# A change to a kernel

A Trainium2 kernel in Tile for eight cores. Each change is traced through the code before it is run; then its result is given, and at the end why.

## The inputs

From the reference program:

~~~python
kernel_name = 'mk_xattn_ffn_d1_seqx_r4_e6dd6f'
~~~

The reference program's inputs, by name, type and shape, before any split over the cores:

~~~text
x: bfloat16 [32, 128, 512]
ctx_2048: bfloat16 [32, 128, 512]
mask_Bx1xSxS_fk0: bfloat16 [32, 1, 128, 128]
L0_xattn_Wq: bfloat16 [512, 512]
L0_xattn_Wk: bfloat16 [512, 512]
L0_xattn_Wv: bfloat16 [512, 512]
L0_xattn_Wo: bfloat16 [512, 512]
L0_xattn_gate: bfloat16 [1, 32, 1, 1]
L0_ffn_router_w: bfloat16 [8, 512]
L0_ffn_w1: bfloat16 [8, 704, 512]
L0_ffn_w2: bfloat16 [8, 512, 352]
~~~

## The kernel

This version passes the check below. Parts that the changes do not touch are left out, as marked.

~~~python
import numpy as np
import ml_dtypes
from contextlib import ExitStack
from concourse import mybir
import concourse.bass as bass
from concourse.replica_groups import get_cc_xor_peer_info
BF = mybir.dt.bfloat16
F32 = mybir.dt.float32
F16 = mybir.dt.float16
ACT = mybir.ActivationFunctionType
ALU = mybir.AluOpType
AX = mybir.AxisListType
ENG = mybir.EngineType
ALLE = (ENG.PE, ENG.Activation, ENG.DVE, ENG.Pool, ENG.SP)
# ... lines 15 to 20 stand in the diff
def input_shard_spec():
    return {
        "x": (ALLC, None, None),
# ... lines 24 to 28 left out
def _consts():
# ... lines 30 to 34 left out
    rope = np.stack([cos * 0.25, sin * 0.25, cos, sin], 1).astype(np.float32)
    ident = np.eye(128, dtype=np.float32)
# ... lines 37 to 45 left out
def kernel(tc, ins, outs):
# ... lines 47 to 54 left out
    with ExitStack() as es:
        P1 = es.enter_context(tc.sbuf_pool(name="const", bufs=1))
        W3 = es.enter_context(tc.sbuf_pool(name="work3", bufs=3))
        ea = ExitStack()
        PA = ea.enter_context(tc.sbuf_pool(name="attn", bufs=1))
        WK = ea.enter_context(tc.sbuf_pool(name="work", bufs=2))
        WT = ea.enter_context(tc.sbuf_pool(name="workt", bufs=3))
        ew = ExitStack()
        PSU = es.enter_context(tc.psum_pool(name="psu", bufs=6))
        PSO = es.enter_context(tc.psum_pool(name="pso", bufs=2))
# ... lines 65 to 68 left out
        def pmb():
            return PSU.tile([128, 1024], BF, name="pmb", tag="u")
        xs = PA.tile([128, 4, 512], BF, name="xs")
        cs = PA.tile([128, 4, 512], BF, name="cs")
        wq = PA.tile([128, 4, 512], BF, name="wq")
        wk = PA.tile([128, 4, 512], BF, name="wk")
        wv = PA.tile([128, 4, 512], BF, name="wv")
        wo = PA.tile([128, 4, 512], BF, name="wo")
        ident = P1.tile([128, 128], BF, name="ident")
        gt = PA.tile([128, 32], BF, name="gt")
        rope = PA.tile([128, 4, 16], F32, name="rope")
        ms = PA.tile([128, 4, 128], BF, name="ms")
        PW = ew.enter_context(tc.sbuf_pool(name="wts", bufs=1))
        w1 = PW.tile([128, 6, 512], BF, name="w1")
        w2 = PW.tile([128, 4, 352], BF, name="w2")
# ... lines 84 to 86 left out
        tri, iota, tri8 = cst[:, 0:128], cst[:, 128:256], cst[:, 256:320]
# ... lines 88 to 90 left out
        rw = PW.tile([8, 512], BF, name="rw")
# ... lines 92 to 117 left out
        NB = 3
        QA, KA, AKA, VA, AVA = [], [], [], [], []
# ... lines 120 to 122 left out
        for i in range(NB):
            if i < 2:
                eng = (nc.vector, nc.gpsimd)[i]
# ... lines 126 to 135 left out
            av = PA.tile([128, 32, 17], BF, name=f"ava{i}")
            nc.gpsimd.memset(av[:, :, 16:17], 1.0)
            VA.append(v); AVA.append(av)
        x2 = P1.tile([128, 4, 512], F32, name="x2")
# ... lines 140 to 145 left out
        yd = nc.dram_tensor("yd", [NBLK * 128, 512], BF)
        negM = PA.tile([128, 4], F32, name="negM")
        mk = PA.tile([128, 4], BF, name="mk")
        badall = PA.tile([128, 8, 1], F32, name="badall")
        rcs = PA.tile([128, 4, 4, 2, 8], F32, name="rcs")
        fl = PA.tile([128, 4, 2], F32, name="fl")
        bad = PA.tile([128, 1], F32, name="bad")
        def rstd(mv, n):
            v = WK.tile([128, n], F32, name=f"rv{n}")
            y = WK.tile([128, n], F32, name=f"ry{n}")
            nc.gpsimd.tensor_scalar(v[:], mv[:, :, 1], 1e-5, None, ALU.add)
            nc.gpsimd.tensor_tensor(y[:], v[:], nhalf[:, 0:n], ALU.pow)
            return y
        def stats(mv, i, src):
            st = WK.tile([128, 6], F32, name="st")
            nc.vector.bn_stats(st[:], src)
# ... lines 162 to 190 stand in the diff
            t1 = WK.tile([128, 32, 16], BF, name="t1")
            t2 = WK.tile([128, 32, 16], BF, name="t2")
            for hf in range(2):
                nc.gpsimd.tensor_tensor(
                    t2[:, :, hf * 8 : hf * 8 + 8], qs[:, :, (1 - hf) * 8 : (1 - hf) * 8 + 8],
# ... lines 196 to 384 stand in the diff
            if b >= NT:
                cf = WK.tile([128, 8], F32, name="cf")
                cw = WK.tile([128, 8], BF, name="cw")
                nc.vector.tensor_scalar(cf[:], OH[:, 0, b, :], CW[:, b, 0:1], None, ALU.mult)
                nc.vector.scalar_tensor_tensor(cw[:], OH[:, 1, b, :], CW[:, b, 1:2], cf[:], ALU.mult, ALU.add)
# ... lines 390 to 416 stand in the diff
        def weights():
# ... lines 418 to 424 stand in the diff
                c = 0
                for g in range(2):
# ... lines 427 to 457 stand in the diff
        I32, U32 = mybir.dt.int32, mybir.dt.uint32
        regs = []
# ... lines 460 to 466 stand in the diff
                for u in range(t):
# ... lines 468 to 473 stand in the diff
            nb = PM.tile([128, 1, 8], F32, name="nb", bufs=1)
            nc.vector.tensor_scalar(nb[:, 0, :], tot, 0.5, None, ALU.is_gt)
            g = PM.tile([128, NT, 8], F32, name="g", bufs=1)
            nc.vector.tensor_scalar(g[:], rk, 127.5, None, ALU.is_gt)
            for k in range(1, NT):
                nc.vector.scalar_tensor_tensor(nb[:, 0, :], tot, 128.0 * k + 0.5, nb[:, 0, :], ALU.is_gt, ALU.add)
            bp = PM.tile([128, 2, NT, 8], F32, name="bp", bufs=1)
            for k in range(2, NT):
                nc.vector.scalar_tensor_tensor(g[:], rk, 128.0 * k - 0.5, g[:], ALU.is_gt, ALU.add)
            nc.vector.scalar_tensor_tensor(bp[:, 1, :, :], g[:], -128.0, rk, ALU.mult, ALU.add)
            st8 = PM.tile([128, 8, 8], F32, name="st8", bufs=1)
            nc.vector.tensor_tensor(st8[:], nb[:].broadcast_to([128, 8, 8]), tri8.rearrange("p (a b) -> p a b", a=8), ALU.mult)
# ... lines 486 to 517 stand in the diff
                X[i] = PM.tile([128, 512], BF, name="xr", bufs=4)
            nc.gpsimd.indirect_dma_start(out=X[i][:], out_offset=None, in_=h2d[:, :],
                                         in_offset=bass.IndirectOffsetOnAxis(ap=idx[:, i : i + 1], axis=0))
        def block1(XT, G, i):
            wb = every[:, bass.ds(regs[i], 1), :]
# ... lines 523 to 531 left out
            G[i] = PM.tile([128, 352], BF, name="ga", bufs=3)
            nc.vector.scalar_tensor_tensor(G[i][:], tg[:], 0.5, pu[:, :352], ALU.mult, ALU.mult)
        def gtrans(G, j):
            pt = pmb()
# ... lines 536 to 541 left out
        def block2(gT, j):
# ... lines 543 to 547 left out
            nc.scalar.copy(y[:], p[:])
            nc.sync.dma_start(yd[j * 128 : j * 128 + 128, :], y[:])
        def blocks(i0, i1, depth=4, X=None):
            X, XT, G = {} if X is None else X, {}, {}
            def tx(i):
# ... lines 553 to 565 stand in the diff
                j = i - 2
                if j >= i0:
                    gT = gtrans(G, j)
                if i < i1:
                    block1(XT, G, i)
                if j >= i0:
                    block2(gT, j)
        def loadregs():
            _, regs[:] = nc.values_load_multi_w_load_instructions(
                ei[0:1, 0:NBLK], engines=(ENG.PE,), min_val=0, max_val=7, skip_runtime_bounds_check_because="clamped to 0..7")
        def extra():
            used = nc.values_load(ei[0:1, NBLK : NBLK + 1], engines=ALLE, min_val=0, max_val=NBLK,
# ... lines 578 to 586 stand in the diff
                ys[t, c] = yc = PM.tile([128, 512], BF, name="xr", bufs=4)
                nc.gpsimd.indirect_dma_start(out=yc[:], out_offset=None, in_=yd[:, :],
                                             in_offset=bass.IndirectOffsetOnAxis(ap=SL[:, c, t : t + 1], axis=0))
            def add(t):
                for c in range(2):
                    o = x2[:, t, :] if c == 0 else ov[:, t, :]
                    nc.vector.scalar_tensor_tensor(o, ys[t, c][:], CW[:, t, c : c + 1], x2[:, t, :], ALU.mult, ALU.add)
# ... lines 594 to 615 stand in the diff
                        for k in range(4):
                            nc.tensor.matmul(pg[:n, q * 128 : q * 128 + 128], ew1[:, k, q * 352 + o : q * 352 + o + n], xx[:, k, :],
                                             start=(k == 0), stop=(k == 3), skip_group_check=True)
                    th = W3.tile([128, 128], BF, name="thd")
                    nc.scalar.activation(th[:n, :], pg[:n, 0:128], ACT.Tanh, scale=0.5)
# ... lines 621 to 630 stand in the diff
                    for m, (o, n) in enumerate(MT):
                        nc.tensor.matmul(p[:, :w], acts[:n, e * 3 + m, :], ew2[:n, m, i * w : i * w + w],
# ... lines 633 to 638 stand in the diff
            cT = WK.tile([128, 4, 128], BF, name="cT")
            KT = WT.tile([128, 2, 8, 128], BF, name="KT")
            QT = WK.tile([128, 8, 128], BF, name="QT")
            QT2 = WT.tile([128, 8, 128], BF, name="QT2")
            cb = WK.tile([128, 512], BF, name="h2")
            nc.sync.dma_start(cb[:], ctx[b, :, :])
            transpose4(hT[:], hs[:, b, :], "act")
            transpose4(cT[:], cb, "act")
            for dst, c in ((Q, 0), (K, 2)):
                t1, t2 = rope_mul(proj(hT, wq if c == 0 else wk), c, c + 1)
                nc.vector.tensor_tensor(dst[:, :, 0:16], t1[:], t2[:], ALU.add)
# ... lines 650 to 658 stand in the diff
                    for j in range(4):
                        t = sc()
                        tv = t[:].rearrange("p (a k) -> p a k", a=4)
                        if s == 0:
                            nc.tensor.matmul(tv, ident[:], ms[:, b : b + 1, :].broadcast_to([128, 4, 128]), start=True, stop=False, skip_group_check=True)
# ... lines 664 to 667 left out
            nc.vector.tensor_scalar(m[:], m[:], -1.0, None, ALU.mult)
            pc = WK.tile([128, 2, 32], BF, name="pc")
            for i in range(3):
                nc.vector.tensor_copy(pc[:], m[:])
# ... lines 672 to 678 stand in the diff
                O = Ot[:, :272].rearrange("p (s h d) -> p s h d", s=2, d=17)
                for s in range(2):
                    for k in range(2):
                        j = j2 + k
# ... lines 683 to 686 left out
                        for a in range(4):
                            nc.tensor.matmul(t[:, a * 128 : a * 128 + 128], KT[32 * j : 32 * j + 32, s, g4 + a, :], QT2[32 * j : 32 * j + 32, g4 + a, :],
                                             start=(s == 1), stop=True, skip_group_check=True)
                        pT = W3.tile([128, 4, 128], BF, name="pT", bufs=4)
                        nc.scalar.activation(pT[:].rearrange("p a k -> p (a k)"), t[:], ACT.Exp)
                        for a in range(4):
                            nc.tensor.matmul(O[:, s, a * 2 + k, :], pT[:, a, :], (V, AV)[s][:, (g4 + a) * 4 + j, :], start=True, stop=True, skip_group_check=True)
                rg = WK.tile([128, 2, 8], F32, name="rg")
                nc.vector.reciprocal(rg[:], O[:, :, :, 16])
                nc.vector.tensor_tensor(rg[:], rg[:], gts[:, u], ALU.mult)
                o1 = WK.tile([128, 2, 8, 16], F32, name="o1")
                nc.vector.tensor_tensor(o1[:], O[:, :, :, 0:16], rg[:].unsqueeze(3).broadcast_to([128, 2, 8, 16]), ALU.mult)
                ov_ = att4[:, b].rearrange("p (g j d) -> p g j d", j=4, d=16)[:, g4 : g4 + 4, j2 : j2 + 2, :]
                of = o1[:].rearrange("p s (a k) d -> p s a k d", k=2)
# ... lines 701 to 710 stand in the diff
            flags["bi"] = bi = PM.tile([1, 1], I32, name="bi", bufs=1)
            nc.vector.tensor_copy(bi[:], p[0:1, 0:1])
        def fallback():
            flag = nc.values_load(flags["bi"][0:1, 0:1], engines=ALLE, min_val=0, max_val=65535,
                                  skip_runtime_bounds_check_because="a count of at most 8 * 128 * 12 rows")
            with tc.If(flag > 0):
# ... lines 717 to 724 left out
                for b in range(4):
                    drain(tail(b))
                drain(dispatch())
                loadregs()
                drain(blocks(0, NBLK))
                drain(combine(6, again))
                for e in range(0, 8, 4):
# ... lines 732 to 740 stand in the diff
        acts = PM.tile([128, 24, 128], BF, name="acts", bufs=1)
        idx = PM.tile([128, NBLK], U32, name="ix", bufs=1)
        ei = PM.tile([1, NBLK + 1], I32, name="ei", bufs=1)
        SL = PM.tile([128, 2, NT], U32, name="sl", bufs=1)
        X0 = {}
        full = [nc.dram_tensor(f"full{t}", [8, 128, 512], BF)[:, :, :] for t in range(4)]
# ... lines 747 to 763 stand in the diff
    nc = tc.nc
    cols = slice(c0, c0 + w)
    src = ov[:, t, cols]
    for arm in tc.SwitchCoreId([ENG.Pool, ENG.SP], n=128):
        r = arm.logical % 8
        if r != 0:
            pi = get_cc_xor_peer_info(arm.logical, r, node_id_4=arm.node_id_4)
            cc.remote_dma(full[t][r, :, cols], src, remote_sem=cc.sems[ch], pid=pi.peer_pid,
                          routing_id=pi.peer_routing_id, dma_engine_mask=pi.peer_dma_mask)
        else:
            if ch == 1:
                cc.wait_entry_barrier(synchronizes=full)
# ... lines 776 to 779 left out
            cc.wait_inc(cc.sems[ch], total, acquire=[full[t]])
            nc.sync.dma_start(outv[t, 0, :, cols], src)
            nc.sync.dma_start(outv[t, 1:8, :, cols], full[t][1:8, :, cols])
~~~

## The check

Each version is built for the chip and then run in the instruction-level simulator with its race detector on. The run must end, and the outputs must be finite and agree with the reference within bounds. A version can fail by a data race, a semaphore race, a deadlock, NaN or inf, wrong values, a read of memory that it has not written, or a refusal by the build. The simulator fills memory that was never written with NaN and refuses most reads of bytes that still belong to an earlier tile. Tile gives a tile its slot at its first write; tiles of one tag take their slots in the order in which the code first writes them, while other ready work may be reordered; a deadlock over slots is found when the kernel is built. The race detector takes semaphore waits and drains, with what follows from them, as order. Queue order serves between TensorE's matmuls and transposes, except in the row-tile case below; on another engine it does not order a compute instruction's write after an earlier compute instruction's read, whatever the distance. It also counts as data races, when nothing orders them, two engines on one PSUM bank and 32-partition quadrant, reads included; two matmuls from different row tiles of one tiling mode into one bank and quadrant; and two Pool instructions in which different Q7 cores both read or both write the same 16 partitions, the cores being counted from each operand's start partition. A wait on an engine's compute instruction covers its earlier compute instructions. Most reads of SBUF or PSUM bytes last written under another tensor's name are refused, padding included.

## Change 1, to the kernel above

~~~diff
--- before.py
+++ after.py
@@ -15,6 +15,13 @@
 NT = 3
 NBLK, NST = 13, 9
 SUM_HI, SUM_LO = 1e30, 1e-33
+ORDER = (
+    "c0c0n0n0c0n1k0n1k0k0v0m0m0k0c0c0q0k0c0c0k0k1q0k0c1k1r0c1r0q0k1c0v0r0k1r0c1n3c2q0q0c1r0k1r0c2m0q1n2w0q1s0c1k1w0s0v1a0k1v1"
+    "c1n2n3r1s0a0c1k2c1r1r1q1k2s0c2q1r1c2a0a0s0q1q2r1a0q2r1s0a0a0w0s0a0s1v2v2c2a0a1s0w0q2k2w0k2c2w0c3a0c3a0s1s1c3a0c3w0w0t0c2"
+    "k2k2k3q2a1k2q2k3t0a1s1c3c2a1k3s1r2c3r2t0w0a1k3t0a1w0s1r2r2w0a1q3w0t0q3s1k3a1s1r2w0k3a1a1w0t0t0a1r2k3a1s2s2v3r3a2w0r3v3s2"
+    "a2r3s2t1a2t1q3q3a2s2r3a2a2t1s2q3r3a2s2a2t1s2r3t0c3t1a2a2c3t1a2t1a2s3t2a3t2s3t2t0s3a3t2s3t1a3t2a3t2t2t1t0a3t1t2t2s3t2s3a3"
+    "d0a3d0s3a3d0a3s3a3a3d0d0a3d0t1t2t0"
+)
 GROUP = [list(range(8))]
 ALLC = ("core_a", "core_b", "hbm")
 MT = [(0, 128), (128, 128), (256, 96)]
@@ -162,29 +169,30 @@
             nc.vector.bn_aggr(mv[:, i, :], st[:])
         def norm(dst, src, mv, rs, i):
             nc.vector.tensor_scalar(dst, src, mv[:, i, 0:1], rs[:, i : i + 1], ALU.subtract, ALU.mult)
-        def transpose4(dst, src, eng):
-            pt = pmb()
-            for k in range(4):
-                nc.tensor.transpose(pt[:, k * 128 : k * 128 + 128], src[:, k * 128 : k * 128 + 128], ident[:])
-            v = pt[:, :512].rearrange("p (k t) -> p k t", k=4)
+        def copy(dst, v, eng):
             if eng == "act":
                 nc.scalar.copy(dst, v)
             else:
                 nc.vector.tensor_copy(dst, v)
+        def turn4(src):
+            pt = pmb()
+            for k in range(4):
+                nc.tensor.transpose(pt[:, k * 128 : k * 128 + 128], src[:, k * 128 : k * 128 + 128], ident[:])
+            return pt[:, :512].rearrange("p (k t) -> p k t", k=4)
+        def turn8(src):
+            pt = pmb()
+            for g in range(8):
+                nc.tensor.transpose(pt[:, g * 128 : g * 128 + 128], src[:, g * 4 : g * 4 + 4, :].rearrange("p a b -> p (a b)"), ident[:])
+            return pt[:].rearrange("p (g t) -> p g t", t=128)
+        def transpose4(dst, src, eng):
+            copy(dst, turn4(src), eng)
         def proj(xT, w):
             p = pm()
             for k in range(4):
                 nc.tensor.matmul(p[:], xT[:, k, :], w[:, k, :], start=(k == 0), stop=(k == 3))
             return p
-        def transposeG(dst, src, g0, g1, eng):
-            pt = pmb()
-            for g in range(g0, g1):
-                nc.tensor.transpose(pt[:, (g - g0) * 128 : (g - g0) * 128 + 128], src[:, g * 4 : g * 4 + 4, :].rearrange("p a b -> p (a b)"), ident[:])
-            v = pt[:, : (g1 - g0) * 128].rearrange("p (g t) -> p g t", t=128)
-            if eng == "act":
-                nc.scalar.copy(dst, v)
-            else:
-                nc.vector.tensor_copy(dst, v)
+        def transpose8(dst, src, eng):
+            copy(dst, turn8(src), eng)
         def rope_mul(p, c, s):
             qs = WK.tile([128, 32, 16], BF, name="qs")
             nc.scalar.copy(qs[:].rearrange("p h d -> p (h d)"), p[:])
@@ -196,189 +204,183 @@
                     rope[:, s : s + 1, hf * 8 : hf * 8 + 8].broadcast_to([128, 32, 8]), ALU.mult)
             nc.gpsimd.tensor_tensor(t1[:], qs[:], rope[:, c : c + 1, :].broadcast_to([128, 32, 16]), ALU.mult)
             return t1, t2
-        def masks():
-            pt = pmb()
-            for b in range(4):
-                nc.tensor.transpose(pt[:, b * 128 : b * 128 + 128], ms[:, b, :], ident[:])
-            nc.vector.tensor_reduce(mk[:], pt[:, :512].rearrange("p (b q) -> p b q", b=4), AX.X, ALU.max)
-            nc.vector.tensor_reduce(negM[:], ms[:], AX.X, ALU.max)
-            nc.vector.tensor_scalar(negM[:], negM[:], -1.0, None, ALU.mult)
-            mn = WK.tile([128, 4], F32, name="mn")
-            nc.vector.tensor_reduce(mn[:], pt[:, :512].rearrange("p (b q) -> p b q", b=4), AX.X, ALU.min)
-            nc.vector.tensor_tensor(mn[:], mk[:], mn[:], ALU.is_gt)
-            nc.vector.tensor_reduce(bad[:], mn[:], AX.X, ALU.add)
         state = {}
         hs = PA.tile([128, 4, 512], BF, name="hs")
         def ln1(b):
-            yield [f"x{b}"], "D.7 G.7", []
             mv = WK.tile([128, 1, 2], F32, name="mv1")
             stats(mv, 0, xs[:, b, :])
             rs = rstd(mv, 1)
-            yield [], "D.32", [f"hs{b}"]
+            yield
             norm(hs[:, b, :], xs[:, b, :], mv, rs, 0)
-        def front(b):
-            i = b % NB
-            fe, FE = ("act", "A.5") if b < 1 else ("dve", "D.35")
-            f8, F8 = ("act", "A.95") if b < 1 else ("dve", "D.6")
-            yield [f"c{b}", f"fa{b - 2}", f"fb{b - 3}", f"bk{b - 3}"], "P.27 " + FE, []
-            Q, K, AK = QA[b % 2], KA[b % 2], AKA[b % 2]
-            hT = WK.tile([128, 4, 128], BF, name="hT")
-            cT = WK.tile([128, 4, 128], BF, name="cT")
-            KT = WT.tile([128, 2, 8, 128], BF, name="KT")
-            QT = WK.tile([128, 8, 128], BF, name="QT")
-            QT2 = WT.tile([128, 8, 128], BF, name="QT2")
-            state[b] = (KT, QT, QT2)
-            transpose4(cT[:], cs[:, b, :], fe)
-            yield [f"hs{b}"], "P.27 A.48", []
-            transpose4(hT[:], hs[:, b, :], "act")
-            yield ["wk"], "P1.05 A.48", []
-            p = proj(cT, wk)
-            nc.scalar.copy(AK[:, :, 0:16], p[:].rearrange("p (h d) -> p h d", d=16))
-            yield ["wq", "rope"], "P1.05 A.48 G2.4", [f"tq{b}"]
-            p = proj(hT, wq)
-            tq = rope_mul(p, 0, 1)
-            yield [], "P.53 " + F8, [f"kt1{b}"]
-            transposeG(KT[:, 1, :, :], AK, 0, 8, f8)
-            yield [], "P1.05 A.48 G2.4", [f"tk{b}"]
-            p = proj(hT, wk)
-            tk = rope_mul(p, 2, 3)
-            yield ["wv"], "P1.05 A.48", []
-            p = proj(hT, wv)
-            nc.scalar.copy(VA[i][:, :, 0:16], p[:].rearrange("p (h d) -> p h d", d=16))
-            yield [f"tq{b}", f"fb{b - 2}"], "D.34 P.53 D.6", [f"qt{b}"]
-            nc.vector.tensor_tensor(Q[:, :, 0:16], tq[0][:], tq[1][:], ALU.add)
-            transposeG(QT[:], Q, 0, 8, "dve")
-            yield ["wv"], "P1.05 A.48", []
-            p = proj(cT, wv)
-            nc.scalar.copy(AVA[i][:, :, 0:16], p[:].rearrange("p (h d) -> p h d", d=16))
-            yield [f"tk{b}", "mk"], "D.45 P.53 " + F8, [f"fa{b}"]
-            nc.vector.tensor_tensor(K[:, :, 0:16], tk[0][:], tk[1][:], ALU.add)
+        def part(b, k):
+            if (b, k) not in state:
+                state[b, k] = {"KT": lambda: WT.tile([128, 2, 8, 128], BF, name="KT"), "hT": lambda: WK.tile([128, 4, 128], BF, name="hT"),
+                               "cT": lambda: WK.tile([128, 4, 128], BF, name="cT"), "QT": lambda: WK.tile([128, 8, 128], BF, name="QT"),
+                               "QT2": lambda: WT.tile([128, 8, 128], BF, name="QT2")}[k]()
+            return state[b, k]
+        def heads(p):
+            return p[:].rearrange("p (h d) -> p h d", d=16)
+        def front_c(b):
+            fe = "act" if b < 1 else "dve"
+            pt = turn4(cs[:, b, :])
+            yield
+            copy(part(b, "cT")[:], pt, fe)
+            yield
+            p = proj(part(b, "cT"), wk)
+            yield
+            nc.scalar.copy(AKA[b % 2][:, :, 0:16], heads(p))
+            yield
+            pt = turn8(AKA[b % 2])
+            yield
+            copy(part(b, "KT")[:, 1, :, :], pt, fe)
+            yield
+            p = proj(part(b, "cT"), wv)
+            yield
+            nc.scalar.copy(AVA[b % NB][:, :, 0:16], heads(p))
+        def front_q(b):
+            pt = turn4(hs[:, b, :])
+            yield
+            copy(part(b, "hT")[:], pt, "act")
+            yield
+            p = proj(part(b, "hT"), wq)
+            yield
+            t1, t2 = rope_mul(p, 0, 1)
+            yield
+            nc.vector.tensor_tensor(QA[b % 2][:, :, 0:16], t1[:], t2[:], ALU.add)
+            yield
+            pt = turn8(QA[b % 2])
+            yield
+            copy(part(b, "QT")[:], pt, "dve")
+        def front_k(b):
+            K = KA[b % 2]
+            p = proj(part(b, "hT"), wk)
+            yield
+            t1, t2 = rope_mul(p, 2, 3)
+            yield
+            nc.vector.tensor_tensor(K[:, :, 0:16], t1[:], t2[:], ALU.add)
             nc.vector.tensor_copy(K[:, :, 16:17], mk[:, b : b + 1].unsqueeze(2).broadcast_to([128, 32, 1]))
-            transposeG(KT[:, 0, :, :], K, 0, 8, f8)
+            yield
+            pt = turn8(K)
+            yield
+            copy(part(b, "KT")[:, 0, :, :], pt, "act" if b < 1 else "dve")
+        def front_v(b):
+            p = proj(part(b, "hT"), wv)
+            yield
+            nc.scalar.copy(VA[b % NB][:, :, 0:16], heads(p))
         def rowmax(b):
-            yield [f"qt{b}", f"kt1{b}"], "P.35 D1.2", []
-            Q = QA[b % 2]
-            KT, QT, QT2 = state[b]
+            Q, KT, QT = QA[b % 2], part(b, "KT"), part(b, "QT")
             m = WK.tile([128, 8, 4], F32, name="m")
-            def smax(j2):
+            for j2 in (0, 2):
                 ts = [sc(), sc()]
                 for g in range(8):
                     for dj in range(2):
                         j = j2 + dj
                         nc.tensor.matmul(ts[dj][:, g * 64 : g * 64 + 64], QT[32 * j : 32 * j + 16, g, :],
                                          KT[32 * j : 32 * j + 16, 1, g, 0:64], start=True, stop=True, skip_group_check=True)
+                yield
                 for dj in range(2):
                     nc.vector.tensor_reduce(m[:, :, j2 + dj], ts[dj][:].rearrange("p (a k) -> p a k", a=8), AX.X, ALU.max)
-            smax(0)
-            yield [], "P.35 D1.6", [f"m0{b}"]
-            smax(2)
-            nc.vector.tensor_scalar(Q[:, :, 17], m[:].rearrange("p g j -> p (g j)"), -1.0, -60.0, ALU.mult, ALU.add)
-            yield [f"m0{b}"], "P.53 D.6", [f"q0{b}", f"q1{b}", f"fb{b}"]
-            transposeG(QT2[:], Q, 0, 8, "dve")
-        att4 = cs
-        def back(b):
-            yield [f"q0{b}", f"fa{b}", f"bk{b - 1}"], "", []
-            i = b % NB
-            KT, QT, QT2 = state[b]
-            att = att4[:, b]
-            def scores(u, s):
+                if j2:
+                    nc.vector.tensor_scalar(Q[:, :, 17], m[:].rearrange("p g j -> p (g j)"), -1.0, -60.0, ALU.mult, ALU.add)
+                yield
+            pt = turn8(Q)
+            yield
+            copy(part(b, "QT2")[:], pt, "dve")
+        UNITS = [(u, s) for u in range(4) for s in range(2)]
+        probs = {}
+        def scores(b):
+            KT, QT2 = part(b, "KT"), part(b, "QT2")
+            for n, (u, s) in enumerate(UNITS):
                 ts = [sc(), sc()]
-                qq = QT2
                 g4, j2 = (u // 2) * 4, (u % 2) * 2
                 for a in range(4):
                     for k in range(2):
                         j = j2 + k
-                        g = g4 + a
-                        c = a * 128
-                        nc.tensor.matmul(ts[k][:, c : c + 128], KT[32 * j : 32 * j + 32, s, g, :],
-                                         qq[32 * j : 32 * j + 32, g, :], start=True, stop=True, skip_group_check=True)
-                ps = []
+                        nc.tensor.matmul(ts[k][:, a * 128 : a * 128 + 128], KT[32 * j : 32 * j + 32, s, g4 + a, :],
+                                         QT2[32 * j : 32 * j + 32, g4 + a, :], start=True, stop=True, skip_group_check=True)
+                probs[b, n] = []
                 for k in range(2):
                     pT = W3.tile([128, 4, 128], BF, name="pT", bufs=4)
                     nc.scalar.activation(pT[:].rearrange("p a k -> p (a k)"), ts[k][:], ACT.Exp,
                                          bias=(negM[:, b : b + 1] if s == 0 else 0.0))
-                    ps.append(pT)
-                return ps
-            def av(O, u, s, ps):
-                vv = (VA, AVA)[s][i]
+                    probs[b, n].append(pT)
+                yield
+        att4 = cs
+        def attend(b):
+            for n, (u, s) in enumerate(UNITS):
+                vv = (VA, AVA)[s][b % NB]
                 g4, j2 = (u // 2) * 4, (u % 2) * 2
+                if s == 0:
+                    Ot = PSO.tile([128, 512], F32, name="O")
+                    O = Ot[:, :272].rearrange("p (s h d) -> p s h d", s=2, d=17)
                 for k in range(2):
                     for a in range(4):
-                        nc.tensor.matmul(O[:, s, a * 2 + k, :], ps[k][:, a, :], vv[:, (g4 + a) * 4 + j2 + k, :],
+                        nc.tensor.matmul(O[:, s, a * 2 + k, :], probs[b, n][k][:, a, :], vv[:, (g4 + a) * 4 + j2 + k, :],
                                          start=True, stop=True, skip_group_check=True)
-            def finish(O, u):
-                g4, j2 = (u // 2) * 4, (u % 2) * 2
+                yield
+                if s == 0:
+                    continue
                 rc = rcs[:, b, u, :, :]
                 nc.vector.reciprocal(rc, O[:, :, :, 16])
                 rg = WK.tile([128, 2, 8], F32, name="rg")
                 nc.vector.tensor_tensor(rg[:], rc, gts[:, u], ALU.mult)
                 o1 = WK.tile([128, 2, 8, 16], F32, name="o1")
                 nc.vector.tensor_tensor(o1[:], O[:, :, :, 0:16], rg[:].unsqueeze(3).broadcast_to([128, 2, 8, 16]), ALU.mult)
-                ov_ = att.rearrange("p (g j d) -> p g j d", j=4, d=16)[:, g4 : g4 + 4, j2 : j2 + 2, :]
+                ov_ = att4[:, b].rearrange("p (g j d) -> p g j d", j=4, d=16)[:, g4 : g4 + 4, j2 : j2 + 2, :]
                 of = o1[:].rearrange("p s (a k) d -> p s a k d", k=2)
                 eng = nc.vector if u == 3 else nc.gpsimd
                 eng.tensor_tensor(ov_, of[:, 0], of[:, 1], ALU.add)
-            units = [(u, s) for u in range(4) for s in range(2)]
-            Os, ps = {}, {}
-            for n in range(-1, 8):
-                for k in (0, 1) if n < 0 else (n + 2,):
-                    if k < 8:
-                        u, s = units[k]
-                        yield [f"q{u // 2}{b}", f"fa{b}", f"bk{b - 1}"], "P.27 A.97", [f"p{b}{k}"]
-                        ps[k] = scores(u, s)
-                if n >= 0:
-                    u, s = units[n]
-                    yield [f"p{b}{n}"], "P.24" + (" D.17 D.15 D.4 G.42" if s else ""), [f"o{b}", f"bk{b}"] if n == 7 else []
-                    if s == 0:
-                        Ot = PSO.tile([128, 512], F32, name="O")
-                        Os[u] = Ot[:, :272].rearrange("p (s h d) -> p s h d", s=2, d=17)
-                    av(Os[u], u, s, ps[n])
-                    if s == 1:
-                        finish(Os[u], u)
-            r2 = rcs[:, b].rearrange("p u s h -> p (u s h)")
-            nc.vector.tensor_reduce(fl[:, b, 0:1], r2, AX.X, ALU.max)
-            nc.vector.tensor_reduce(fl[:, b, 1:2], r2, AX.X, ALU.min)
-            nc.vector.scalar_tensor_tensor(bad[:], fl[:, b, 0:1], SUM_HI, bad[:], ALU.is_gt, ALU.add)
-            nc.vector.scalar_tensor_tensor(bad[:], fl[:, b, 1:2], SUM_LO, bad[:], ALU.is_lt, ALU.add)
+                if u == 3:
+                    r2 = rcs[:, b].rearrange("p u s h -> p (u s h)")
+                    nc.vector.tensor_reduce(fl[:, b, 0:1], r2, AX.X, ALU.max)
+                    nc.vector.tensor_reduce(fl[:, b, 1:2], r2, AX.X, ALU.min)
+                    nc.vector.scalar_tensor_tensor(bad[:], fl[:, b, 0:1], SUM_HI, bad[:], ALU.is_gt, ALU.add)
+                    nc.vector.scalar_tensor_tensor(bad[:], fl[:, b, 1:2], SUM_LO, bad[:], ALU.is_lt, ALU.add)
+                yield
         def tail(b):
-            yield [f"o{b}"], "P.27 A.48", []
+            pt = turn4(att4[:, b])
+            yield
             aT = WK.tile([128, 4, 128], BF, name="aT")
-            transpose4(aT[:], att4[:, b], "act")
-            yield ["wo"], "P1.05 D.6 D.75 D.15 G.7", [f"r{b}"]
+            copy(aT[:], pt, "act")
+            yield
             p = proj(aT, wo)
+            yield
             nc.vector.tensor_tensor(x2[:, b, :], p[:], xs[:, b, :], ALU.add)
             mv = WK.tile([128, 1, 2], F32, name="mv1")
             stats(mv, 0, x2[:, b, :])
             rs = rstd(mv, 1)
-            yield [f"r{b}"], "D.46", [f"h{b}"]
+            yield
             h2 = WK.tile([128, 512], BF, name="h2")
             norm(h2[:], x2[:, b, :], mv, rs, 0)
-            yield [f"h{b}"], "P.27 A.48", []
             h2T = h2T3
             if b < NT:
                 nc.sync.dma_start(h2d[b * 128 : b * 128 + 128, :], h2[:])
                 h2T = WK.tile([128, 4, 128], BF, name="h2T")
-            transpose4(h2T[:], h2, "act")
-            yield ["rT"], "P.13 D.2 D.2 D.2 A.2", [f"e{b}"]
+            yield
+            pt = turn4(h2)
+            yield
+            copy(h2T[:], pt, "act")
+            yield
             p = pm()
             for k in range(4):
                 nc.tensor.matmul(p[:, :8], h2T[:, k, :], rT[:, k, :], start=(k == 0), stop=(k == 3))
+            yield
             lg = WK.tile([128, 8], F32, name="lg")
             nc.vector.tensor_copy(lg[:], p[:, :8])
             tp = WK.tile([128, 8], F32, name="tp")
             nc.vector.max(tp[:], lg[:])
+            dl = WK.tile([128, 1], F32, name="dl")
+            nc.vector.tensor_tensor(dl[:], tp[:, 1:2], tp[:, 0:1], ALU.subtract)
             mi = WK.tile([128, 8], mybir.dt.uint32, name="mi")
             nc.vector.max_index(mi[:], tp[:], lg[:])
             mf = WK.tile([128, 2, 1], F32, name="mf")
             nc.vector.tensor_copy(mf[:, :, 0], mi[:, 0:2])
-            dl = WK.tile([128, 1], F32, name="dl")
-            nc.vector.tensor_tensor(dl[:], tp[:, 1:2], tp[:, 0:1], ALU.subtract)
             ex = WK.tile([128, 1], F32, name="ex")
             nc.scalar.activation(ex[:], dl[:], ACT.Exp)
-            yield [f"e{b}"], "D.25 D.2 D.2 D.2", [f"tl{b}"]
+            yield
             nc.vector.tensor_tensor(OH[:, :, b, :], iota[:, 0:8].unsqueeze(1).broadcast_to([128, 2, 8]), mf[:].broadcast_to([128, 2, 8]), ALU.is_equal)
             nc.vector.tensor_tensor(OM[:, b, :], OH[:, 0, b, :], OH[:, 1, b, :], ALU.add)
-            yield [f"e{b}"], "D.25 D.2", [f"tw{b}"]
+            yield
             nc.vector.tensor_scalar(dl[:], ex[:], 1.0, None, ALU.add)
             nc.vector.reciprocal(CW[:, b, 0:1], dl[:])
             nc.vector.tensor_tensor(CW[:, b, 1:2], ex[:], CW[:, b, 0:1], ALU.mult)
@@ -390,27 +392,17 @@
                 pt = pmb()
                 nc.tensor.transpose(pt[:8, :128], cw[:], ident[:])
                 nc.vector.tensor_copy(cwT[:], pt[:8, :128])
-        tok = dict.fromkeys("x0 x1 x2 x3 c0 c1 c2 c3 wk wq wv wo rope w1 w2 ms gt rw ev".split(), 0)
-        for b in range(-4, 0):
-            for n in ("fa", "fb", "bk"):
-                tok[f"{n}{b}"] = 0
-        TAIL = (0.25, 0.33, 0.55, 0.65, 0.75, 0.82, 0.9)
+        def drain(g):
+            for _ in g:
+                pass
         def run(*streams):
-            todo = []
-            for si, (g, n, t0, d) in enumerate(streams):
-                todo += [(t0 + d * f, si) for f in (n if isinstance(n, tuple) else [(k + 0.5) / n for k in range(n)])]
-            todo = [si for _, si in sorted(todo)]
-            head = [next(st[0]) for st in streams]
-            while todo:
-                for k, si in enumerate(todo):
-                    if head[si] is None or all(n in tok for n in head[si][0]):
-                        break
-                todo.pop(k)
-                if head[si] is not None:
-                    for g in head[si][2]:
-                        tok[g] = 0
-                    head[si] = next(streams[si][0], None)
-            assert all(h is None for h in head)
+            todo = sorted((t, i) for i, (_, times) in enumerate(streams) for t in times)
+            for _, i in todo:
+                next(streams[i][0], None)
+            for g, _ in streams:
+                assert next(g, 0) == 0
+        def spread(n, t0, d):
+            return [t0 + d * (k + 0.5) / n for k in range(n)]
         mine = PW.tile([128, 4352], BF, name="mine")
         every = P1.tile([128, 8, 4352], BF, name="every")
         rT = PA.tile([128, 4, 8], BF, name="rT")
@@ -418,7 +410,6 @@
             w1t = mine[:, 0:2816].rearrange("p (k c) -> p k c", k=4)
             w2t = mine[:, 2816:4352].rearrange("p (m c) -> p m c", m=3)
             for k in range(4):
-                yield ["w1"], "P.35 A.65", []
                 if k == 0:
                     nc.gpsimd.memset(w2t[96:128, 2, :], 0.0)
                 pt = pmb()
@@ -427,31 +418,42 @@
                     for m, (o, n) in enumerate(MT):
                         nc.tensor.transpose(pt[:, c : c + n], w1[:n, g * 3 + m, k * 128 : k * 128 + 128], ident[:n, :n])
                         c += n
+                yield
                 nc.scalar.copy(w1t[:, k, :], pt[:, :704])
+                yield
             for m, (o, n) in enumerate(MT):
-                yield ["w2"], "P.27 A.5", []
                 pt = pmb()
                 for a in range(4):
                     nc.tensor.transpose(pt[:n, a * 128 : a * 128 + 128], w2[:, a, o : o + n], ident[:])
+                yield
                 nc.scalar.copy(w2t[:n, m, :], pt[:n, :512])
-            yield [], "", []
+                yield
             with tc.collective(replica_groups=GROUP, shared_outs=[every[:]], sems=1) as cc:
                 (recv,) = cc.sems
                 cc.remote_dma_broadcast_einops(every[:], mine[:], remote_sem=recv, repeat="R p f -> S p R f")
                 cc.wait_inc(recv, 16, acquire=[every[:]])
         def misc():
-            yield ["ms"], "P.27 D.6 D.6 D.1", ["mk"]
-            masks()
-            yield ["gt", "rw"], "A.12", ["rT"]
             pt = pmb()
-            for k in range(4):
-                nc.tensor.transpose(pt[:, k * 8 : k * 8 + 8], rw[:, k * 128 : k * 128 + 128], ident[:8, :8])
-            nc.vector.tensor_copy(rT[:].rearrange("p k e -> p (k e)"), pt[:, :32])
+            for b in range(4):
+                nc.tensor.transpose(pt[:, b * 128 : b * 128 + 128], ms[:, b, :], ident[:])
+            yield
+            nc.vector.tensor_reduce(mk[:], pt[:, :512].rearrange("p (b q) -> p b q", b=4), AX.X, ALU.max)
+            nc.vector.tensor_reduce(negM[:], ms[:], AX.X, ALU.max)
+            nc.vector.tensor_scalar(negM[:], negM[:], -1.0, None, ALU.mult)
+            mn = WK.tile([128, 4], F32, name="mn")
+            nc.vector.tensor_reduce(mn[:], pt[:, :512].rearrange("p (b q) -> p b q", b=4), AX.X, ALU.min)
+            nc.vector.tensor_tensor(mn[:], mk[:], mn[:], ALU.is_gt)
+            nc.vector.tensor_reduce(bad[:], mn[:], AX.X, ALU.add)
+            yield
             nc.gpsimd.memset(gts[:], 1.0)
             for u in range(4):
                 g4, j2 = (u // 2) * 4, (u % 2) * 2
                 nc.scalar.activation(gts[:, u, 1, :].rearrange("p (a k) -> p a k", k=2),
                                      gt[:].rearrange("p (g j) -> p g j", j=4)[:, g4 : g4 + 4, j2 : j2 + 2], ACT.Tanh)
+            pt = pmb()
+            for k in range(4):
+                nc.tensor.transpose(pt[:, k * 8 : k * 8 + 8], rw[:, k * 128 : k * 128 + 128], ident[:8, :8])
+            nc.vector.tensor_copy(rT[:].rearrange("p k e -> p (k e)"), pt[:, :32])
             for t in range(NT):
                 nc.vector.tensor_scalar(tokid[:, t : t + 1], cst[:, 320:321], 128.0 * t, None, ALU.add)
         ov = xs
@@ -460,7 +462,6 @@
         onef = P1.tile([128, 1], F32, name="onef")
         nc.gpsimd.memset(onef[:], 1.0)
         def dispatch():
-            yield [f"tl{t}" for t in range(NT)], "P.2", []
             p = pm()
             for t in range(NT):
                 nc.tensor.matmul(p[:, t * 8 : t * 8 + 8], tri, OM[:, t, :], start=True, stop=(t == 0), skip_group_check=True)
@@ -468,6 +469,7 @@
                     nc.tensor.matmul(p[:, t * 8 : t * 8 + 8], ones[:], OM[:, u, :], start=False, stop=(u == t - 1), skip_group_check=True)
             for t in range(NT):
                 nc.tensor.matmul(p[:, NT * 8 : NT * 8 + 8], ones[:], OM[:, t, :], start=(t == 0), stop=(t == NT - 1), skip_group_check=True)
+            yield
             rt = PM.tile([128, NT * 8 + 8], F32, name="rt", bufs=1)
             nc.vector.tensor_copy(rt[:], p[:, 0 : NT * 8 + 8])
             rk, tot = rt[:, 0 : NT * 8].rearrange("p (t e) -> p t e", t=NT), rt[:, NT * 8 : NT * 8 + 8]
@@ -486,32 +488,35 @@
             st = PM.tile([128, 1, 8], F32, name="st_", bufs=1)
             nc.vector.tensor_reduce(st[:, 0, :], st8[:], AX.X, ALU.add)
             nc.vector.tensor_tensor(bp[:, 0, :, :], g[:], st[:].broadcast_to([128, NT, 8]), ALU.add)
+            yield
+            en = PM.tile([1, 1, 8], F32, name="en", bufs=1)
+            nc.vector.tensor_tensor(en[:, 0, :], st[0:1, 0, :], nb[0:1, 0, :], ALU.add)
+            le = PM.tile([1, NBLK, 8], F32, name="le", bufs=1)
+            nc.vector.tensor_tensor(le[:], en[:].broadcast_to([1, NBLK, 8]), iota[0:1, 0:NBLK].unsqueeze(2).broadcast_to([1, NBLK, 8]), ALU.is_le)
+            eb = PM.tile([1, NBLK], F32, name="eb", bufs=1)
+            nc.vector.tensor_reduce(eb[:], le[:], AX.X, ALU.add)
             pr = PM.tile([128, 2, 2, NT * 8], F32, name="pr", bufs=1)
             for c in range(2):
                 nc.vector.tensor_tensor(pr[:, c], bp[:].rearrange("p b t e -> p b (t e)"),
                                         OH[:, c, 0 : NT, :].rearrange("p t e -> p (t e)").unsqueeze(1).broadcast_to([128, 2, NT * 8]), ALU.mult)
             V = PM.tile([128, 2, 2, NT, 1], F32, name="V", bufs=1)
             nc.vector.tensor_reduce(V[:].rearrange("p c b t o -> p (c b t o)"), pr[:].rearrange("p c b (t e) -> p (c b t) e", e=8), AX.X, ALU.add)
+            yield
+            nc.vector.tensor_scalar(ei[:, 0:NBLK], eb[:], 7.0, None, ALU.min)
+            nc.vector.tensor_copy(ei[:, NBLK : NBLK + 1], en[:, 0, 7:8])
             A = PM.tile([128, 2, NT, 128], F16, name="A", bufs=1)
             B = PM.tile([128, 2, NT, NBLK], F16, name="B", bufs=1)
             for c in range(2):
                 nc.vector.tensor_tensor(A[:, c], iota.unsqueeze(1).broadcast_to([128, NT, 128]), V[:, c, 1].broadcast_to([128, NT, 128]), ALU.is_equal)
                 nc.vector.tensor_tensor(B[:, c], iota[:, 0:NBLK].unsqueeze(1).broadcast_to([128, NT, NBLK]), V[:, c, 0].broadcast_to([128, NT, NBLK]), ALU.is_equal)
                 nc.vector.tensor_tensor(B[:, c], B[:, c], tokid[:].unsqueeze(2).broadcast_to([128, NT, NBLK]), ALU.mult)
-            yield [], "P.3 D.2", ["ds"]
+            yield
             p = pm()
             for c in range(2):
                 for t in range(NT):
                     nc.tensor.matmul(p[:, 0:NBLK], A[:, c, t, :], B[:, c, t, :], start=(c + t == 0), stop=(c + t == NT))
+            yield
             nc.vector.tensor_copy(idx[:], p[:, 0:NBLK])
-            en = PM.tile([1, 1, 8], F32, name="en", bufs=1)
-            nc.vector.tensor_tensor(en[:, 0, :], st[0:1, 0, :], nb[0:1, 0, :], ALU.add)
-            le = PM.tile([1, NBLK, 8], F32, name="le", bufs=1)
-            nc.vector.tensor_tensor(le[:], en[:].broadcast_to([1, NBLK, 8]), iota[0:1, 0:NBLK].unsqueeze(2).broadcast_to([1, NBLK, 8]), ALU.is_le)
-            eb = PM.tile([1, NBLK], F32, name="eb", bufs=1)
-            nc.vector.tensor_reduce(eb[:], le[:], AX.X, ALU.add)
-            nc.vector.tensor_scalar(ei[:, 0:NBLK], eb[:], 7.0, None, ALU.min)
-            nc.vector.tensor_copy(ei[:, NBLK : NBLK + 1], en[:, 0, 7:8])
             nc.vector.scalar_tensor_tensor(SL[:], V[:, :, 0, :, 0], 128.0, V[:, :, 1, :, 0], ALU.mult, ALU.add)
         def gather(X, i):
             if i not in X:
@@ -553,13 +558,12 @@
                 if i < i1:
                     XT[i] = PM.tile([128, 4, 128], BF, name="xT")
                     transpose4(XT[i][:], X[i], "dve")
-            yield ["ix"], "", []
             for i in range(i0, min(i0 + depth, i1)):
                 if i not in X:
                     gather(X, i)
             tx(i0)
             for i in range(i0, i1 + 2):
-                yield [], "", ["y"] if i == i1 + 1 else []
+                yield
                 if i + depth < i1:
                     gather(X, i + depth)
                 tx(i + 1)
@@ -578,9 +582,6 @@
                                   skip_runtime_bounds_check_because="the number of blocks")
             with tc.If(used > NST):
                 drain(blocks(NST, NBLK))
-        def drain(g):
-            for _ in g:
-                pass
         def combine(ch, full):
             ys = {}
             def ga(t, c):
@@ -594,22 +595,21 @@
             def send(t):
                 send_chunk(tc, cc, ch + t, t, 0, 512, full, ov, outv)
             for f, *a in ((ga, 0, 0), (ga, 0, 1), (ga, 1, 0), (ga, 1, 1), (add, 0), (ga, 2, 0), (ga, 2, 1), (send, 0), (add, 1), (send, 1), (add, 2), (send, 2)):
-                yield [], "", []
                 f(*a)
+                yield
         def weighted(e0, e1):
             for e in range(e0, e1):
-                yield ["tw3"], "", []
                 p = pm()
                 nc.tensor.matmul(p[:, :128], sel[:, e, :], cwT[:], start=True, stop=True)
                 cb = W3.tile([128, 1, 128], BF, name="cb")
                 nc.scalar.copy(cb[:, 0, :], p[:, :128])
                 xw[e] = PM.tile([128, 4, 128], BF, name="xw", bufs=5)
                 nc.gpsimd.tensor_tensor(xw[e][:], h2T3[:], cb[:].broadcast_to([128, 4, 128]), ALU.mult)
+                yield
         def dense1(e0, e1):
             for e in range(e0, e1):
                 ew1 = every[:, e, 0:2816].rearrange("p (k c) -> p k c", k=4)
                 for m, (o, n) in enumerate(MT):
-                    yield [], "", ["ac"] if (e, m) == (7, 2) else []
                     pg = pm()
                     for q in range(2):
                         xx = (h2T3[:], xw[e])[q]
@@ -621,10 +621,10 @@
                     tg = W3.tile([128, 128], BF, name="tgd")
                     nc.vector.scalar_tensor_tensor(tg[:n, :], th[:n, :], 1.0, pg[:n, 0:128], ALU.add, ALU.mult)
                     nc.vector.tensor_tensor(acts[:n, e * 3 + m, :], tg[:n, :], pg[:n, 128:256], ALU.mult)
+                    yield
         def dense2(splits, ch, full):
             w = 512 // splits
             for i in range(splits):
-                yield ["ac"], "", []
                 p = PSO.tile([128, 512], F32, name="O")
                 for e in range(8):
                     ew2 = every[:, e, 2816:4352].rearrange("p (m c) -> p m c", m=3)
@@ -633,6 +633,7 @@
                                          start=(e == 0 and m == 0), stop=(e == 7 and m == 2))
                 nc.vector.tensor_tensor(ov[:, 3, i * w : i * w + w], p[:, :w], x2[:, 3, i * w : i * w + w], ALU.add)
                 send_chunk(tc, cc, ch + 3 + i, 3, i * w, w, full, ov, outv)
+                yield
         def exact(b):
             Q, K, AK, V, AV = QA[0], KA[0], AKA[0], VA[0], AVA[0]
             hT = WK.tile([128, 4, 128], BF, name="hT")
@@ -650,9 +651,9 @@
             for dst, xT, w in ((AK, cT, wk), (V, hT, wv), (AV, cT, wv)):
                 p = proj(xT, w)
                 nc.scalar.copy(dst[:, :, 0:16], p[:].rearrange("p (h d) -> p h d", d=16))
-            transposeG(KT[:, 0, :, :], K, 0, 8, "dve")
-            transposeG(KT[:, 1, :, :], AK, 0, 8, "dve")
-            transposeG(QT[:], Q, 0, 8, "dve")
+            transpose8(KT[:, 0, :, :], K, "dve")
+            transpose8(KT[:, 1, :, :], AK, "dve")
+            transpose8(QT[:], Q, "dve")
             m = WK.tile([128, 2, 32], F32, name="mx")
             for s in range(2):
                 for g4 in range(0, 8, 4):
@@ -672,7 +673,7 @@
                 nc.vector.tensor_tensor(m[:], m[:], pc[:], ALU.subtract)
                 for s in range(2):
                     nc.vector.tensor_copy(Q[:, :, 16 + 3 * s + i], pc[:, s, :])
-            transposeG(QT2[:], Q, 0, 8, "dve")
+            transpose8(QT2[:], Q, "dve")
             for u in range(4):
                 g4, j2 = (u // 2) * 4, (u % 2) * 2
                 Ot = PSO.tile([128, 512], F32, name="O")
@@ -701,10 +702,9 @@
                 nc.gpsimd.tensor_tensor(ov_, of[:, 0], of[:, 1], ALU.add)
         flags = {}
         def flagsend():
-            yield ["o3"], "", []
             cc.remote_dma_broadcast_einops(badall[:], bad[:], remote_sem=cc.sems[0], repeat="R p f -> S p R f")
             cc.wait_inc(cc.sems[0], 16, acquire=[badall[:]])
-            yield [], "", []
+            yield
             nc.vector.tensor_reduce(fl[:, 0, 0:1], badall[:].rearrange("p r o -> p (r o)"), AX.X, ALU.add)
             p = pm()
             nc.tensor.matmul(p[0:1, 0:1], fl[:, 0, 0:1], onef[:], start=True, stop=True)
@@ -732,9 +732,17 @@
                     drain(weighted(e, e + 4))
                     drain(dense1(e, e + 4))
                 drain(dense2(2, 6, again))
-        run((ln1(0), 2, 0, 0.01), (front(0), 10, 0.02, 0.7), (misc(), 2, 0.35, 0.1), (ln1(1), 2, 0.5, 0.1), (rowmax(0), 3, 0.7, 0.6))
-        with tc.manual_schedule(engines={ENG.PE}):
-            run((back(0), 17, 1.00, 1.00), (front(1), 10, 1.05, 0.80), (rowmax(1), (0.6, 0.68, 0.84), 1.00, 1.00), (ln1(2), 2, 1.30, 0.30), (tail(0), TAIL, 2.00, 1.00), (back(1), 17, 2.00, 1.00), (front(2), 10, 2.05, 0.80), (rowmax(2), (0.6, 0.68, 0.84), 2.00, 1.00), (ln1(3), 2, 2.30, 0.30), (tail(1), TAIL, 3.00, 1.00), (back(2), 17, 3.00, 1.00), (front(3), 10, 3.05, 0.80), (rowmax(3), (0.6, 0.68, 0.84), 3.00, 1.00), (weights(), 8, 2.20, 1.60))
+        streams = {}
+        for c, f in zip("nckqvrsat", (ln1, front_c, front_q, front_k, front_v, rowmax, scores, attend, tail)):
+            for b in range(4):
+                streams[f"{c}{b}"] = f(b)
+        streams.update(m0=misc(), w0=weights(), d0=dispatch())
+        steps = [ORDER[i : i + 2] for i in range(0, len(ORDER), 2)]
+        first = steps.index("d0")
+        attention = {ENG.PE, ENG.Activation, ENG.DVE, ENG.Pool}
+        with tc.manual_schedule(engines=attention):
+            for n in steps[:first]:
+                next(streams[n], None)
         ew.close()
         PM = ea.enter_context(tc.sbuf_pool(name="moe", bufs=2))
         xw = {}
@@ -747,17 +755,16 @@
         again = [nc.dram_tensor(f"again{t}", [8, 128, 512], BF)[:, :, :] for t in range(4)]
         outv = out.rearrange("(r t) p n -> t r p n", r=8)
         with tc.collective(replica_groups=GROUP, shared_outs=[*full, *again, badall[:]], sems=11) as cc:
-            with tc.manual_schedule(engines={ENG.PE}):
-                run((back(3), 17, 4.00, 1.00), (tail(2), TAIL, 4.00, 1.00), (dispatch(), 2, 4.55, 0.60))
             with tc.manual_schedule(engines={ENG.PE, ENG.Activation, ENG.DVE, ENG.Pool}):
+                for n in steps[first:]:
+                    next(streams[n], None)
                 for i in range(4):
                     gather(X0, i)
                 loadregs()
-                tok["ix"] = 0
-                run((tail(3), 7, -1.5, 6.5), (blocks(0, NST, X=X0), NST + 3, 0, NST + 3), (flagsend(), 2, -1, 12), (weighted(0, 5), 5, 5.1, 4))
+                run((tail(3), (-1, -0.99, -0.5, -0.49, 0.9, 1.2, 1.25, 2, 2.01, 2.8, 4)), (blocks(0, NST, X=X0), spread(NST + 3, 0, NST + 3)), (flagsend(), (2, 10)), (weighted(0, 5), spread(5, 5.1, 4)))
             extra()
             with tc.manual_schedule(engines={ENG.PE, ENG.Activation, ENG.DVE, ENG.Pool}):
-                run((combine(1, full), 12, 0, 0.7), (weighted(5, 8), 3, 0.18, 0.4), (dense1(0, 8), 24, 0, 1), (dense2(2, 1, full), 2, 1, 0.1))
+                run((combine(1, full), spread(12, 0, 0.7)), (weighted(5, 8), spread(3, 0.18, 0.4)), (dense1(0, 8), spread(24, 0, 1)), (dense2(2, 1, full), spread(2, 1, 0.1)))
             fallback()
         ea.close()
 def send_chunk(tc, cc, ch, t, c0, w, full, ov, outv):
~~~

### Trace

1. Hunks in order.
- ORDER: a string of two-character steps that replaces the token and time scheduler for attention.
- transpose4/transposeG become copy, turn4, turn8 and transpose8, so a PSUM tile of tag "u" (6 slots) now lives across steps.
- masks moves into misc. front splits into front_c, front_q, front_k and front_v, with tiles made lazily by part(). back splits into scores (pT, 4 slots) and attend ("O", 2 slots).
- tail gets finer steps, and dl moves before mi. run is simplified. weights, misc and dispatch lose their tokens, and the dispatch arithmetic is reordered.
- blocks, combine, weighted, dense1, dense2 and flagsend get plain yields. exact uses transpose8.
- The driver walks ORDER under `manual_schedule` for PE, Activation, DVE and Pool, split at the first "d0". `ew.close()` lies between the two parts.

2. Which stream does each letter mean? `zip("nckqvrsat", (ln1, front_c, front_q, front_k, front_v, rowmax, scores, attend, tail))` gives k = front_q and q = front_k. The start is c0 c0 n0 n0 c0 n1 k0 n1 k0 k0 v0 m0 m0 k0. k0.2 writes hT before k0.3, v0.1 and q0.1 read it. The letters fit the order.

3. Does any read precede its write in the trace? KT0 half 1 is written at c0.6 and QT0 at k0.7, both before r0.1. mk is written at m0.2 and read at q0.3. KT0 half 0 is written at q0.5 and QT2 of batch 0 at r0.6, both before s0.1. In the middle, KT1 and its QT2 come from c1.6, q1.5 and r1.6, before s1.1. At the end, q3.5 and r3.6 precede s3.1. gts is set in m0.3, before a0.3. These hold.

4. Do the shared buffers get overwritten early? QA[0] is rewritten at k2.5, after r0.5. QA[1] is rewritten at k3.5, after r1.5. AKA[1] is rewritten at c3.4, after c1.5. VA[0] is rewritten at v3.2 and AVA[0] at c3.8, both after a0.12. The data order is sound.

5. Do six "u" slots suffice, taking sc and pm (left out) to use the same tag as pmb? First peak: v0, the c0 value projection, q0, k0.6 and k1.1 make 5. q0.2 and k0.7 then free two. At r0.1 the live tiles are v0, c0, c1 and two score tiles, again 5. Middle of the order: t0.1, c2.7, k2.6, k3.1 and q2.4 make 5, and k2.7, q2.5 and k3.2 free three. Late in the order, r3.3's two tiles, t1.1 or t1.3, and q3.4 stay at 3 or fewer. No step asks for a seventh.

6. pT and O: scores n writes two pT tiles and attend n reads them. After s0.1 and s0.2, four are live; a0.1 frees two before s0.3. At s1.1 the live pairs are s0.7's and s1.1's; a1.1 frees the latter before s0.8. At the end, s3.2, s3.3, a3.2, s3.4, a3.4 stay at four. For O, a1.1 and a0.10 hold two, and a0.12 frees one. Both fit.

7. WK tags have two slots: `WK = ea.enter_context(tc.sbuf_pool(name="work", bufs=2))`. mv1 is held by n3.1 and n2.1 until n2.2 and n3.2, and tail's first mv1 follows at t0.4. For cT, c3.2 follows c1.7, the last read of cT1. For t1 and t2, k3.4 and q3.2 are the two holders. These fit.

8. tail's own WK tiles are next. By its yields, step 9 makes lg, tp, dl, mi, mf and ex. Step 10 reads mf. Step 11 runs `nc.vector.tensor_scalar(dl[:], ex[:], 1.0, None, ALU.add)`, then the reciprocal of dl and a product with ex. So dl and ex stay live from step 9 to step 11. When do three tails hold them at once?

9. Counting "t0": one in the second string line, six in the third (steps 2 to 7), three in the fourth (8, 9, 10), and one in the last, which ends `d0t1t2t0`. So t0.11 is the very last step. "t1" has ten in the fourth line, and t1.11 is in the last. "t2" has ten in the fourth line, and t2.11 is in the last. Each total is 11, matching the eleven steps of tail.

10. The fourth line from t0.9 on: t0.9, s3, a3, t2.4, s3, t1.8, a3, t2.5, a3, t2.6, t2.7, t1.9, t0.10, a3, t1.10, t2.8, t2.9. At t0.9 dl takes slot one, and at t1.9 slot two. At t2.9 `nc.vector.tensor_tensor(dl[:], ...)` is the first write of a third dl. mf of batch 0 has been released by t0.10; dl of batch 0 has not, because t0.11 still writes and reads it, and dl of batch 1 waits on t1.11 likewise. ex is caught the same way on Activation.

11. Can the order bend? DVE is in `attention`, so its instructions keep the written order. The third dl write waits for a release that t0.11 or t1.11 on DVE would cause, and those come later. Could the split into two manual blocks help? In the second block the order is d0, a3, d0, ..., then t1.11 and t0.11. d0.1's matmul reads OM[:, 2, :], written at t2.10, which needs mf from t2.9, behind the stuck write. d0.2 on DVE reads that PSUM result and precedes t1.11. The cycle closes across the split as well. No `bufs=` override stands on dl or ex.

12. The old text hid this: the tail there ran `e{b}` to `tw{b}` inside a window of its own, so tails 0 and 1 were finished before tail 2 reached its dl. The new order parks the three weight computations behind dispatch.

13. The rest, briefly. w0 occurs fifteen times before d0, so its broadcast is emitted before `ew.close()`. d0 occurs six times, matching its five yields. The later run lists have 11, 12, 2 and 5 times for tail, blocks, flagsend and weighted, so `assert next(g, 0) == 0` holds.

14. Weighing: data order and PSUM counts close. The three simultaneous dl and ex tiles over two slots do not, on any schedule that honours the written DVE order. The slot cycle should be found when the kernel is built, before any simulation. Forecast: deadlock.

Verdict before the run: it deadlocks (chance of passing: 4 in 100).

### Result

The version deadlocked.

~~~text
concourse.bass_interp.DeadlockException: Deadlock detected!
Tile dl_1768 (needed by I-1769, InstTensorTensor from kernel.py::373) is waiting for a slot of tag 'dl' (without tag= or offset=, a tile's tag is its name) of pool 'work' (bufs=2); all of that tag's slots are held by dl_1652, dl_1739.
If the tiles on a line above must be live at the same time, raise bufs= for their tag or give some of them another tag.
Core 0, ins I-1771, InstMaxIndex from kernel.py::375 deadlocked waiting for instruction I-1769, InstTensorTensor from kernel.py::373 to start in instruction I-1771
Core 0, ins I-1773, InstTensorCopy from kernel.py::377 deadlocked waiting for instruction I-1771, InstMaxIndex from kernel.py::375 to complete in instruction I-1773
Core 0, ins I-1775, InstActivation from kernel.py::379 deadlocked waiting for instruction I-1769, InstTensorTensor from kernel.py::373 to complete in instruction I-1775
Core 0, ins I-1787, InstActivation from kernel.py::304 deadlocked waiting for instruction I-1775, InstActivation from kernel.py::379 to start in instruction I-1787
Core 0, ins I-1789, InstActivation from kernel.py::304 deadlocked waiting for instruction I-1787, InstActivation from kernel.py::304 to start in instruction I-1789
Core 0, ins I-1790, InstTensorTensor from kernel.py::381 deadlocked waiting for instruction I-1773, InstTensorCopy from kernel.py::377 to complete in instruction I-1790
Core 0, ins I-1791, InstTensorTensor from kernel.py::382 deadlocked waiting for instruction I-1790, InstTensorTensor from kernel.py::381 to complete in instruction I-1791
Core 0, ins I-1803, InstActivation from kernel.py::304 deadlocked waiting for instruction I-1789, InstActivation from kernel.py::304 to start in instruction I-1803
Core 0, ins I-1806, InstReciprocal from kernel.py::324 d
~~~

## Trying a fix

Steps 8 to 10 of the trace already found this: dl_1768 is the third `dl`, written by I-1769 at t2.9. Its holders dl_1652 and dl_1739 are those of tails 0 and 1, kept until t0.11 and t1.11. `ex` has the same lifetime; both need three slots. The message is cut.

~~~diff
--- before.py
+++ after.py
@@ -370,5 +370,5 @@
             tp = WK.tile([128, 8], F32, name="tp")
             nc.vector.max(tp[:], lg[:])
-            dl = WK.tile([128, 1], F32, name="dl")
+            dl = WK.tile([128, 1], F32, name="dl", bufs=3)
             nc.vector.tensor_tensor(dl[:], tp[:, 1:2], tp[:, 0:1], ALU.subtract)
             mi = WK.tile([128, 8], mybir.dt.uint32, name="mi")
@@ -376,5 +376,5 @@
             mf = WK.tile([128, 2, 1], F32, name="mf")
             nc.vector.tensor_copy(mf[:, :, 0], mi[:, 0:2])
-            ex = WK.tile([128, 1], F32, name="ex")
+            ex = WK.tile([128, 1], F32, name="ex", bufs=3)
             nc.scalar.activation(ex[:], dl[:], ACT.Exp)
             yield
~~~

Three slots let t2.9 write `dl` and `ex` while tails 0 and 1 keep theirs. Tail 3 takes its slots after t0.11, so no fourth is needed. `mf` stays at two, since t0.10 precedes t2.9. The cost is two more four-byte tiles per partition plus padding, against a space total that left-out lines hide. A later PSUM or slot cycle, or a race hidden so far, is the remaining risk. Chance of passing: 83 in 100.

The patched version passed the check.

The run confirms that three slots each for `dl` and `ex` suffice; no chip ran the patched version. `ex` was raised together with `dl`, so its edit is not proven alone. The patch cures the fault for the check and keeps `ORDER` whole. It adds no order and gives up only the space of two small tiles.

## Why change 1 failed

The rule is slots per tag, stated by the check's text and by the message: tiles live at the same time need a slot each, and a fixed engine order cannot bring a release forward. Before the change, `tail(0)` and `tail(1)` ended inside the second `run`, and `tail(2)` began in the next one, so two slots were enough.

On a chip. The build stops while the instructions are being ordered, so no program exists and nothing reaches a chip.

The trace in hindsight. Steps 8 to 11 decided it: the lifetime of the two tiles, the count over `ORDER` and the DVE order, all borne out by the message and by the passing run.

Step 12 holds. It leaves out that for the old tails 0 to 2 only `ENG.PE` was held to the written order.

Step 5 rested on the left-out `sc` and `pm`, as it said. Its late count of 3 leaves out the two score tiles that a step `s2` makes while r3.3's two and q3.4's are live, which makes 5 on the same assumption. The first message did not test it; the patched version passed with the six "u" slots and the order unchanged, so they suffice.

To carry over. When a change fixes the instruction order of an engine and interleaves several instances of one routine, count for each tag how many tiles are between first write and last use at once, and compare with `bufs`.
